# A change to a kernel

A Trainium2 kernel in raw Bass. Each change is traced through the code before it is run; then its result is given, and at the end why.

## The inputs

The reference program's inputs, by name, type and shape:

~~~text
L0_attn_x: float32 [8, 256, 128]
L0_attn_W_in: float32 [256, 128]
L0_attn_W_conv: float32 [128, 1, 4]
L0_attn_b_conv: float32 [128]
L0_attn_W_xproj: float32 [32, 128]
L0_attn_W_dt: float32 [128, 128]
L0_attn_b_dt: float32 [128]
L0_attn_A_log: float32 [128, 16]
L0_attn_ln_gamma: float32 [128]
L0_attn_ln_beta: float32 [128]
L0_attn_W_out: float32 [128, 128]
L0_attn_b_out: float32 [128]
L0_ffn_gate_w: float32 [8, 128]
L0_ffn_gate_up_w: float32 [8, 1024, 128]
L0_ffn_down_w: float32 [8, 128, 512]
~~~

## The kernel

This version passes the check below. Parts that the changes do not touch are left out, as marked.

~~~python
from contextlib import ExitStack
import concourse.bass as bass
from concourse import mybir
ALU = mybir.AluOpType
ACT = mybir.ActivationFunctionType
AX = mybir.AxisListType
F32 = mybir.dt.float32
F32R = mybir.dt.float32r
BF16 = mybir.dt.bfloat16
I32 = mybir.dt.int32
I16 = mybir.dt.int16
U32 = mybir.dt.uint32
P = 128
B, L, D = 8, 256, 128
T = B * L
C = T // P
GROUPS, GC = 4, C // 4
GT = GC * P
E, F, TOPK = 8, 512, 2
FC = F // P
J = TOPK * C
NT = (T * TOPK - E) // P + E
RING = 3
HEAD = 5
LOOPS = (NT - 1 - HEAD) // RING
GU = 2 * F
WCOLS = GU + FC * D
N = 16
TAPS = 4
PAD = TAPS
BLEN = L + PAD
EPS = 1e-5
BC_PARTS = 3
BCR = BC_PARTS * 2 * N
IN_BANK, Z_BANK, DT_BANK, BC_BANK, DECAY_BANK = 2, 4, 6, 7, 4
Y_BANK = (0, 1, 7, 6)
TURN_BANK = (0, 0, 0)
LOGITS_BANK = (2, 2, 2, 4)
ARRIVALS = 4
DVE_EXPERTS = (2, 3)
POOL_EXPERTS = tuple(e for e in range(E) if e not in DVE_EXPERTS)
ACT_GROUPS = 2
DVE_DELTAS = 3
SPARE_BANK = 5
LAG = 4
K_IOTA, K_TRI, K_CENTRE, K_IDENT = 0, P, 2 * P, 3 * P
K_TILE = 4 * P
K_BLOCK = K_TILE + C
K_P = K_BLOCK + J
K_SEL = K_P + 1
K_COLS = K_SEL + 2 * N
V_BCONV, V_BDT, V_GAMMA, V_BETA, V_CONV = 0, 1, 2, 3, 4
V_ALOG = V_CONV + TAPS
V_COLS = V_ALOG + N
M_INX, M_INZ, M_DT, M_OUT, M_BOUT, M_BC = 0, D, 2 * D, 3 * D, 4 * D, 5 * D
M_GATE = M_BC + BCR
M_COLS = M_GATE + E
assert GU == 2 * FC * D
assert HEAD + LOOPS * RING == NT - 1
def past(value):
    return not isinstance(value, int) or value > 0
def tile_steps(engine, step):
    for i in range(1, HEAD):
        step(i, i % RING)
    with engine.Fori(0, LOOPS) as m:
        for u in range(RING):
            step(m * RING + (HEAD + u), (HEAD + u) % RING)
    step(NT - 1, (NT - 1) % RING)
def macaron_block(nc, x_in, experts_in, consts_in, vectors_in, mats_in, out):
    with ExitStack() as ctx:
        def sb(name, shape, dt=F32):
            return ctx.enter_context(nc.sbuf_tensor(name, shape, dt))
        def sem(name):
            return ctx.enter_context(nc.semaphore(name))
        xn_dram = [nc.dram_tensor(f"xn_rows_{l}", (T, D), F32).ap() for l in range(2)]
        y_dram = [nc.dram_tensor(f"expert_rows_{l}", (TOPK * T, D), F32).ap() for l in range(2)]
        ps = ctx.enter_context(nc.psum_tensor("ps", [P, 8, 512], F32))
# ... lines 78 to 108 left out
        lg = sb("lg", [P, C, E])
        shared = sb("shared", [P, max(8 * GT, C * E * E + (T // GROUPS) * TOPK + 3 * J * NT // 2)])
        beats = shared[:, 0:C * E * E].rearrange("p (c e o) -> p c e o", c=C, e=E)
        rank = sb("rank", [P, C, E])
# ... lines 113 to 128 left out
        JP = J // GROUPS
# ... lines 130 to 156 left out
        ybuf = [rows.rearrange("p (k c d) -> p k c d", k=TOPK, c=GC) for rows in
                [ring_space[:, i * TOPK * GT:(i + 1) * TOPK * GT] for i in range(3)] + [gate[:, 0:TOPK * GT]]]
        arrival = [staging[:, 0, :], staging[:, 1, :], gate[:, 0:WCOLS],
                   hidden[:].rearrange("p r f -> p (r f)")]
        delta = xn[:].rearrange("p c d -> p (c d)")
        hc = shared[:, 0:4 * GT].rearrange("p (r t) -> p r t", r=4)
        silu = shared[:, 4 * GT:6 * GT].rearrange("p (r t) -> p r t", r=2)
        soft = shared[:, 0:4 * GT]
        c_row = shared[:, 4 * GT:8 * GT].rearrange("p (r t) -> p r t", r=4)
        bc = sb("bc", [P, T], BF16)
        bc_rest = hidden[0:2 * 2 * N, 2, :]
        rings = ring_space[:, 0:6 * GT].rearrange("p (r t) -> p r t", r=6)
        out_scaled = shared[:, 0:4 * GT].rearrange("p (q t) -> p q t", q=GROUPS)
        bx, hs = [rings[:, 0], rings[:, 1], gelu, hact], rings[:, 2:6]
        consts_in_s, vectors_in_s, mats_in_s = sem("consts_loaded"), sem("vectors_loaded"), sem("mats_loaded")
# ... lines 172 to 196 left out
        xz_done, silu_done, gate_ready = sem("xz_done"), sem("silu_done"), sem("gate_ready")
        proj_done, abs_done, exp_done, log_done = sem("proj_done"), sem("abs_done"), sem("exp_done"), sem("log_done")
        pos_done = sem("pos_done")
        dg_ready, bc_hi_done, bc_rest_done, bc_mid_done, bc_ready = (
            sem("dg_ready"), sem("bc_hi_done"), sem("bc_rest_done"), sem("bc_mid_done"), sem("bc_ready"))
        cb_added, decay_padded, delta_ready = sem("cb_added"), sem("decay_padded"), sem("delta_ready")
        pool_delta_ready, pool_dg_ready = sem("pool_delta_ready"), sem("pool_dg_ready")
        b_spread, c_spread, c_copied, decay_ready = sem("b_spread"), sem("c_spread"), sem("c_copied"), sem("decay_ready")
        bx_ready, h_ready, hc_ready, hc_summed = sem("bx_ready"), sem("h_ready"), sem("hc_ready"), sem("hc_summed")
# ... lines 206 to 209 left out
        def spread(ap, axis, shape):
            return ap.unsqueeze(axis).to_broadcast(shape)
        def batch_pair(q):
            return xnT[:, 2 * q:2 * q + 2, PAD:BLEN]
        def grp(g):
            return slice(g * GC, (g + 1) * GC)
        def wait_normalised(engine, s, g):
            if s == 2 and g >= ACT_GROUPS:
                engine.wait_ge(xn_last_ready, g - ACT_GROUPS + 1)
            else:
                engine.wait_ge(xn_ready, s * GROUPS + g + 1)
        def w_rest(engine, e, done):
            engine.wait_ge(w_hi_done, e + 1)
            come = arrival[e % ARRIVALS]
            engine.tensor_tensor(w_lo[:, e, :], come[:, 0:GU], w_hi[:, e, :].bitcast(F32), ALU.subtract)
            engine.tensor_tensor(w_down[:, e, :, 1, :], come[:, GU:WCOLS].rearrange("p (f d) -> p f d", f=FC),
                                 w_down[:, e, :, 0, :].bitcast(F32), ALU.subtract).then_inc(done, 1)
        block = ctx.enter_context(nc.Block())
        @block.sync
        def _(sp):
# ... lines 230 to 237 left out
            for l in range(2):
# ... lines 239 to 243 left out
                if l == 0:
                    for e in range(ARRIVALS, E):
                        before = e - ARRIVALS
                        sp.wait_ge(w_hi_done, before + 1)
                        if before in DVE_EXPERTS:
                            sp.wait_ge(w_lo_by_dve, DVE_EXPERTS.index(before) + 1)
                        else:
                            sp.wait_ge(w_lo_by_pool, POOL_EXPERTS.index(before) + 1)
                        sp.dma_start(arrival[e % ARRIVALS], experts_in[:, e, :]).then_inc(w_loaded[e % ARRIVALS], 16)
# ... lines 253 to 262 left out
        def _(pool):
            order = [0]
            def chain(ins):
                order[0] += 1
                ins.then_inc(pool_order, 1)
                pool.wait_ge(pool_order, order[0])
# ... lines 269 to 271 left out
            pool.memset(xnT[:, :, 0:PAD], 0.0).then_inc(xnT_padded, 1)
            chain(pool.memset(neg_half[:], -0.5))
            def rsqrt(s, g):
                v = grp(g)
                pool.wait_ge(var_ready, s * GROUPS + g + 1)
                pool.tensor_tensor(rstd[:, v], var_e[:, v], neg_half[:, v], ALU.pow).then_inc(rstd_ready, 1)
            def rsqrt_y(g):
                v = grp(g)
                pool.wait_ge(yvar_ready, g + 1)
                pool.tensor_tensor(yrstd[:, v], var_y[:, v], neg_half[:, v], ALU.pow).then_inc(yrstd_ready, 1)
            def ffn(l):
                t0 = l * NT
                def get(t):
                    r = t % RING
                    if t >= RING:
                        pool.wait_ge(x_turned, t0 + t - RING + 1)
                    pool.indirect_dma_start(
                        out=xg[:, r, :], out_offset=None, in_=xn_dram[l],
                        in_offset=bass.IndirectOffsetOnAxis(ap=get_i[:, t:t + 1].bitcast(U32), axis=0),
                        bounds_check=T - 1, oob_is_err=False).then_inc(gathered[r], 16)
                def put(t):
                    pool.wait_ge(y_ready, t0 + t + 1)
                    pool.indirect_dma_start(
                        out=y_dram[l], in_=ysb[:, t % RING, :], in_offset=None,
                        out_offset=bass.IndirectOffsetOnAxis(ap=put_i[:, t:t + 1].bitcast(U32), axis=0),
                        bounds_check=TOPK * T - 1, oob_is_err=False).then_inc(scattered[t % RING], 16)
# ... lines 298 to 309 left out
            def scale_experts(l, g):
                pool.wait_ge(y_loaded[g], 16 * TOPK * (l + 1))
                pool.tensor_tensor(ybuf[g][:, 1], ybuf[g][:, 1],
                                   spread(half_w[:, 1, grp(g)], 2, [P, GC, D]), ALU.mult).then_inc(y_scaled[1], 1)
            def mamba():
# ... lines 315 to 325 left out
                pool.wait_ge(cb_added, 1)
                for q in range(DVE_DELTAS, GROUPS):
                    cols = slice(q * GT, (q + 1) * GT)
                    pool.wait_ge(log_done, q + 1)
                    pool.wait_ge(pos_done, q + 1)
                    pool.tensor_tensor(delta[:, cols], delta[:, cols], soft[:, cols], ALU.add
                                       ).then_inc(pool_delta_ready, 1)
                    pool.wait_ge(pool_delta_ready, q - DVE_DELTAS + 1)
                    pool.tensor_tensor(gate[:, cols], gate[:, cols], delta[:, cols], ALU.mult).then_inc(pool_dg_ready, 1)
                    pool.wait_ge(pool_dg_ready, q - DVE_DELTAS + 1)
                def step(k, n, ring_new):
                    pool.wait_ge(h_ready, k + 1)
                    pool.wait_ge(c_copied, k + 1)
                    if not ring_new:
                        pool.wait_ge(hc_summed, k - 3)
                    pool.tensor_tensor(hc[:, n % 4, :], hs[:, n % 4, :], c_row[:, n % 4, :],
                                       ALU.mult).then_inc(hc_ready, 1)
# ... lines 343 to 361 left out
        def _(act):
            def copy_turned(s, g):
                act.wait_ge(xn_turned, s * GROUPS + g + 1)
                nc.scalar.copy(batch_pair(g), ps[:, TURN_BANK[s] + g % 2, :].rearrange("p (b t) -> p b t", b=2)
                               ).then_inc(xnT_ready, 1)
            order = [0]
            def normalise(g):
                act.wait_ge(shift_ready, g + 1)
                act.wait_ge(xn_stored[g], 16)
                for c in range(g * GC, (g + 1) * GC):
                    i = nc.scalar.activation(xn[:, c, :], x[:, c, :], ACT.Identity, bias=shift[:, c:c + 1],
                                             scale=rstd[:, c:c + 1])
                i.then_inc(xn_ready, 1)
            def scale_output(q):
                act.wait_ge(yrstd_ready, q + 1)
                act.wait_ge(out_done, q + 1)
                for c in range(GC):
                    i = nc.scalar.activation(out_scaled[:, q, c * P:(c + 1) * P], ps[:, 2 + q, c * P:(c + 1) * P],
                                             ACT.Copy, scale=yrstd[:, q * GC + c:q * GC + c + 1])
                i.then_inc(out_scaled_s, 1)
            def scale_experts(l, g):
                act.wait_ge(y_loaded[g], 16 * TOPK * (l + 1))
                for c in range(GC):
                    i = nc.scalar.activation(ybuf[g][:, 0, c, :], ybuf[g][:, 0, c, :], ACT.Copy,
                                             scale=half_w[:, 0, g * GC + c:g * GC + c + 1])
                i.then_inc(y_scaled[0], 1)
            def load_table(function, i):
                nc.scalar.activation(table_use[:, i:i + 1], consts[:, 0:1], function)
            def split_weights(e):
                act.wait_ge(w_loaded[e % ARRIVALS], 16 * (e // ARRIVALS + 1))
                come = arrival[e % ARRIVALS]
                nc.scalar.copy(w_hi[:, e, :], come[:, 0:GU])
                nc.scalar.copy(w_down[:, e, :, 0, :], come[:, GU:WCOLS].rearrange("p (f d) -> p f d", f=FC)
                               ).then_inc(w_hi_done, 1)
            def ffn(l):
# ... lines 397 to 400 left out
                def x_hi(t, r):
                    act.wait_ge(x_turned, t0 + t + 1)
                    if past(t0 + t - RING + 1):
                        act.wait_ge(up_done, t0 + t - RING + 1)
                    nc.scalar.copy(xT_hi[:, r, :], ps[:, 0, 0:P]).then_inc(xT_hi_done, 1)
                def act_gelu(t):
                    act.wait_ge(gate_done, t0 + t + 1)
                    if past(t0 + t):
                        act.wait_ge(hact_done, 2 * (t0 + t))
                    nc.scalar.activation(gelu, ps[:, 1, :], ACT.Gelu).then_inc(gelu_done, 1)
                def h_hi(t, r):
                    act.wait_ge(h_turned, t0 + t + 1)
                    if past(t0 + t - RING + 1):
                        act.wait_ge(down_done, t0 + t - RING + 1)
                    nc.scalar.copy(hT_hi[:, r, :], ps[:, 3, :]).then_inc(hT_hi_done, 1)
                def y_first(t):
                    act.wait_ge(down_done, t0 + t + 1)
                    if past(t0 + t):
                        act.wait_ge(y_ready, t0 + t)
                    nc.scalar.copy(ya[:], ps[:, 4, 0:D]).then_inc(ya_done, 1)
                def step(i, r):
                    if not (isinstance(i, int) and i == NT - 1):
                        x_hi(i + 1, (r + 1) % RING)
                    h_hi(i - 1, (r - 1) % RING)
                    act_gelu(i)
                    if not (isinstance(i, int) and i == 1):
                        y_first(i - 2)
                x_hi(0, 0)
                act_gelu(0)
                x_hi(1, 1)
                tile_steps(act, step)
                h_hi(NT - 1, (NT - 1) % RING)
                y_first(NT - 2)
                y_first(NT - 1)
            def mamba():
                def input_silu(q):
                    act.wait_ge(xz_done, q + 1)
                    if q >= 2:
                        act.wait_ge(gate_ready, q - 1)
                    nc.scalar.activation(silu[:, q % 2, :], ps[:, IN_BANK + q % 2, :], ACT.Silu,
                                         bias=vectors[:, V_BCONV:V_BCONV + 1]).then_inc(silu_done, 1)
                def split_bc(q):
                    cols = slice(q * GT, (q + 1) * GT)
                    act.wait_ge(proj_done, q + 1)
                    nc.scalar.copy(bc[0:BCR, cols], ps[0:BCR, BC_BANK, :]).then_inc(bc_hi_done, 1)
                    nc.scalar.activation(soft[:, cols], ps[:, DT_BANK, :], ACT.Abs,
                                         bias=vectors[:, V_BDT:V_BDT + 1]).then_inc(abs_done, 1)
                    act.wait_ge(bc_rest_done, q + 1)
                    nc.scalar.copy(bc[0:2 * 2 * N, cols], bc_rest).then_inc(bc_mid_done, 1)
                def exp_minus(cols, groups):
                    act.wait_ge(abs_done, groups)
                    nc.scalar.activation(soft[:, cols], soft[:, cols], ACT.Exp, scale=-1.0).then_inc(exp_done, 1)
                load_table(ACT.Silu, 0)
                for g in range(3):
                    scale_experts(0, g)
                for j in range(GROUPS + 2):
                    if j < GROUPS:
                        copy_turned(1, j)
                    if j + 3 < GROUPS:
                        scale_experts(0, j + 3)
                    if 1 <= j < GROUPS + 1:
                        input_silu(j - 1)
                    if j == GROUPS + 1:
                        exp_minus(slice(0, (GROUPS - 1) * GT), GROUPS - 1)
                    if j >= 2:
                        split_bc(j - 2)
                    if j == GROUPS:
                        load_table(ACT.Exp, 1)
                exp_minus(slice((GROUPS - 1) * GT, T), GROUPS)
                act.wait_ge(exp_done, 2)
                for q in range(GROUPS):
                    cols = slice(q * GT, (q + 1) * GT)
                    nc.scalar.activation(soft[:, cols], soft[:, cols], ACT.Ln, bias=1.0).then_inc(log_done, 1)
                def decay(q, n):
                    from_delta = delta[:, bass.ds(q * GT, GT)].rearrange("p (b t) -> p b t", b=2)[:, :, 1:L]
                    to = ps[:, DECAY_BANK + n % 2, :].rearrange("p (b t) -> p b t", b=2)[:, :, 1:L]
                    nc.scalar.activation(to, from_delta, ACT.Exp, scale=neg_a[:, n:n + 1]).then_inc(decay_ready, 1)
                def copy_c(k, n, first, ring_new):
                    act.wait_ge(c_spread, k + 1)
                    if not ring_new:
                        act.wait_ge(hc_ready, k - 3)
                    if not first:
                        act.wait_ge(h_ready, k)
                    nc.scalar.copy(c_row[:, n % 4, :], ps[:, 2 + n % 2, :]).then_inc(c_copied, 1)
                act.wait_ge(decay_padded, 1)
                act.wait_ge(delta_ready, 1)
                decay(0, 0)
                for n in range(N):
                    if n == N - 1:
                        act.wait_ge(delta_ready, DVE_DELTAS)
                        act.wait_ge(pool_delta_ready, GROUPS - DVE_DELTAS)
                    copy_c(n, n, n < 1, n < 4)
                    decay((n + 1) // N, (n + 1) % N)
                with act.Fori(1, GROUPS - 1) as q:
                    for n in range(N):
                        copy_c(q * N + n, n, False, False)
                        decay(q + (n + 1) // N, (n + 1) % N)
                for n in range(N):
                    copy_c((GROUPS - 1) * N + n, n, False, False)
                    if n + 1 < N:
                        decay(GROUPS - 1, n + 1)
            for g in range(GROUPS):
                copy_turned(0, g)
                if g:
                    split_weights(g - 1)
            for e in range(GROUPS - 1, E):
                split_weights(e)
            act.wait_ge(setup_mm, 1)
            nc.scalar.copy(conv_w[:].rearrange("p a b -> p (a b)"), ps[:, 5, :]).then_inc(setup_copied, 1)
            act.wait_ge(setup_mm, 2)
            nc.scalar.copy(out_w[:], ps[:, 6, 0:P]).then_inc(setup_copied, 1)
            nc.scalar.activation(neg_a[:], vectors[:, V_ALOG:V_ALOG + N], ACT.Exp).then_inc(act_order, 1)
            order[0] += 1
# ... lines 514 to 529 left out
        def _(pe):
            def keep_clock(n, bank=SPARE_BANK):
                for _ in range(n):
                    pe.matmul(ps[:, bank, :], ones_b[:], spread(ones_b[:], 1, [P, F // P, P]), start=True, stop=True)
            def turn_group(s, g):
                wait_normalised(pe, s, g)
                if g >= 2:
                    pe.wait_ge(xnT_ready, s * GROUPS + g - 1)
                for c in range(GC):
                    t = pe.transpose(ps[:, TURN_BANK[s] + g % 2, c * P:(c + 1) * P], xn[:, g * GC + c, :], ident)
                t.then_inc(xn_turned, 1)
            gu_hi, gu_lo = (w[:].rearrange("p e w -> p (e w)") for w in (w_hi, w_lo))
            dn_hi_lo = w_down[:].rearrange("p e f s d -> p (e f s d)")
            def split_product(acc, x_hi, x_lo, w_cols):
                pe.matmul(acc, x_hi, gu_hi[:, w_cols], start=True, stop=False)
                pe.matmul(acc, x_hi, gu_lo[:, w_cols], start=False, stop=False)
                return pe.matmul(acc, x_lo, gu_hi[:, w_cols], start=False, stop=True)
            def logits(l, g):
                pe.wait_ge(xnT_ready, 2 * l * GROUPS + g + 1)
                for c in range(GC):
                    at = 2 * g + c // 2, PAD + (c % 2) * P
                    m = pe.matmul(ps[:, LOGITS_BANK[g], (g * GC + c) * E:(g * GC + c + 1) * E],
                                  xnT[:, at[0], at[1]:at[1] + P], mats[:, M_GATE:M_GATE + E],
                                  start=True, stop=True)
                m.then_inc(logits_ready, 1)
# ... lines 555 to 569 left out
            def ffn(l):
                t0 = l * NT
                def turn_x(t, r, n):
                    pe.wait_ge(gathered[r], (l * (NT // RING) + n + 1) * 16)
                    if past(t0 + t):
                        pe.wait_ge(xT_ready, t0 + t)
                    pe.transpose(ps[:, 0, 0:P], xg[:, r, :], ident).then_inc(x_turned, 1)
                def gate_p(t, r):
                    pe.wait_ge(xT_ready, t0 + t + 1)
                    if past(t0 + t):
                        pe.wait_ge(gelu_done, t0 + t)
                    split_product(ps[:, 1, :], xT_hi[:, r, :], xT_lo[:, r, :],
                                  bass.ds(weights_at(r), F)).then_inc(gate_done, 1)
                def up_p(t, r):
                    if past(t0 + t):
                        pe.wait_ge(hact_done, 2 * (t0 + t))
                    split_product(ps[:, 2, :], xT_hi[:, r, :], xT_lo[:, r, :],
                                  bass.ds(weights_at(r) + F, F)).then_inc(up_done, 1)
                def turn_h(t):
                    if past(t0 + t):
                        pe.wait_ge(hT_ready, t0 + t)
                    for f in range(FC):
                        if f % 2 == 0:
                            pe.wait_ge(hact_done, 2 * (t0 + t) + f // 2 + 1)
                        m = pe.transpose(ps[:, 3, f * P:(f + 1) * P], hact[:, f * P:(f + 1) * P], ident)
                    m.then_inc(h_turned, 1)
                def down_p(t, r):
                    pe.wait_ge(hT_ready, t0 + t + 1)
                    if past(t0 + t):
                        pe.wait_ge(y_ready, t0 + t)
                    for f in range(FC):
                        w = weights_at(r) + 2 * f * D
                        pe.matmul(ps[:, 4, 0:2 * D], hT_hi[:, r, f * P:(f + 1) * P], dn_hi_lo[:, bass.ds(w, 2 * D)],
                                  start=(f == 0), stop=False, skip_group_check=True)
                        m = pe.matmul(ps[:, 4, 0:D], hT_lo[:, r, f * P:(f + 1) * P], dn_hi_lo[:, bass.ds(w, D)],
                                      start=False, stop=(f == FC - 1), skip_group_check=True)
                    m.then_inc(down_done, 1)
                def read_expert(t, r):
                    pe.reg_load(weights_reg[r], weights_i[0:1, bass.ds(t, 1)])
                def weights_at(r):
                    return pe.snap(weights_reg[r], min_val=0, max_val=(E - 1) * GU)
                pe.wait_ge(index_ready, l + 1)
                pe.wait_ge(w_lo_by_dve, len(DVE_EXPERTS))
                pe.wait_ge(w_lo_by_pool, len(POOL_EXPERTS))
                keep_clock(8)
                read_expert(0, 0)
                read_expert(1, 1)
# ... lines 617 to 620 left out
                def step(i, r):
                    after, before = (r + 1) % RING, (r + 1) % RING
                    if not (isinstance(i, int) and i == NT - 1):
                        n = (i + 1) // RING if isinstance(i, int) else turns_before(i, r)
                        turn_x(i + 1, after, n)
                    turn_h(i - 1)
                    gate_p(i, r)
                    up_p(i, r)
                    if not (isinstance(i, int) and i == 1):
                        down_p(i - 2, before)
                    if not (isinstance(i, int) and i == NT - 1):
                        read_expert(i + 1, after)
                def turns_before(i, r):
                    return loop_m[0] + (HEAD + (r - HEAD) % RING + 1) // RING
                loop_m = [None]
                for i in range(1, HEAD):
                    step(i, i % RING)
                with pe.Fori(0, LOOPS) as m:
                    loop_m[0] = m
                    for u in range(RING):
                        step(m * RING + (HEAD + u), (HEAD + u) % RING)
                step(NT - 1, (NT - 1) % RING)
                turn_h(NT - 1)
                down_p(NT - 2, (NT - 2) % RING)
                down_p(NT - 1, (NT - 1) % RING)
            def mamba():
                def through_w_in(q):
                    if q >= 2:
                        pe.wait_ge(gate_ready, q - 1)
                    pe.wait_ge(xnT_ready, GROUPS + q + 1)
                    for k in range(TAPS):
                        start = PAD - TAPS + 1 + k
                        pe.matmul(ps[:, IN_BANK + q % 2, :], conv_w[:, k, :], xnT[:, 2 * q:2 * q + 2, start:start + L],
                                  start=(k == 0), stop=(k == TAPS - 1))
                    pe.matmul(ps[:, Z_BANK + q % 2, :], mats[:, M_INZ:M_INZ + D], batch_pair(q),
                              start=True, stop=True).then_inc(xz_done, 1)
                def through_w_dt(q):
                    cols = slice(q * GT, (q + 1) * GT)
                    pe.wait_ge(gate_ready, q + 1)
                    if q:
                        pe.wait_ge(abs_done, q)
                        pe.wait_ge(pos_done, q)
                    pe.matmul(ps[0:BCR, BC_BANK, :], mats[:, M_BC:M_BC + BCR], gate[:, cols], start=True, stop=True)
                    pe.matmul(ps[:, DT_BANK, :], mats[:, M_DT:M_DT + D], gate[:, cols],
                              start=True, stop=True).then_inc(proj_done, 1)
                pe.wait_ge(x_moved, 1)
                keep_clock(7)
                for j in range(GROUPS + 2):
                    if 1 <= j < GROUPS + 1:
                        through_w_in(j - 1)
                    if j < GROUPS:
                        turn_group(1, j)
                    if j >= 2:
                        through_w_dt(j - 2)
                def spread_bc(q, n, first):
                    k = q * N + n
                    if not first:
                        pe.wait_ge(bx_ready, k - 1)
                    pe.matmul(ps[:, n % 2, :], sel_b[0:BCR, n:n + 1].to_broadcast([BCR, P]),
                              bc[0:BCR, bass.ds(q * GT, GT)], start=True, stop=True).then_inc(b_spread, 1)
                    if not first:
                        pe.wait_ge(c_copied, k - 1)
                    pe.matmul(ps[:, 2 + n % 2, :], sel_b[0:BCR, N + n:N + n + 1].to_broadcast([BCR, P]),
                              bc[0:BCR, bass.ds(q * GT, GT)], start=True, stop=True).then_inc(c_spread, 1)
                def sum_states(q, n, first):
                    k = q * N + n
                    pe.wait_ge(hc_ready, k + 1)
                    if n == 0 and not first:
                        pe.wait_ge(yT_ready, q)
                    pe.matmul(ps[:, 6, :], ident, hc[:, n % 4, :], start=(n == 0), stop=(n == N - 1)
                              ).then_inc(hc_summed, 1)
                pe.wait_ge(bc_ready, GROUPS)
                for n in range(LAG):
                    spread_bc(0, n, n < 2)
                for n in range(N):
                    sum_states(0, n, True)
                    spread_bc((n + LAG) // N, (n + LAG) % N, False)
                with pe.Fori(1, GROUPS - 1) as q:
                    for n in range(N):
                        sum_states(q, n, False)
                        spread_bc(q + (n + LAG) // N, (n + LAG) % N, False)
                def y_rows(q):
                    pe.wait_ge(yT_ready, q + 1)
                    for c in range(GC):
                        m = pe.transpose(ps[:, Y_BANK[q], c * P:(c + 1) * P], y_chunk(q, c), ident)
                    m.then_inc(y_turned, 1)
                def through_w_out(q):
                    for c in range(GC):
                        m = pe.matmul(ps[:, 2 + q, c * P:(c + 1) * P], y_chunk(q, c), out_w[:], start=True, stop=True)
                    m.then_inc(out_done, 1)
                def y_chunk(q, c):
                    return xnT[:, 2 * q + c // 2, PAD + (c % 2) * P:PAD + (c % 2 + 1) * P]
                for n in range(N):
                    if n == N - 1:
                        pe.wait_ge(bx_ready, GROUPS * N)
                        for q in range(GROUPS - 1):
                            y_rows(q)
                        pe.wait_ge(c_copied, GROUPS * N)
                        through_w_out(0)
                        through_w_out(1)
                    sum_states(GROUPS - 1, n, False)
                    if n + LAG < N:
                        spread_bc(GROUPS - 1, n + LAG, False)
                pe.wait_ge(h_ready, GROUPS * N)
                through_w_out(2)
                y_rows(GROUPS - 1)
                through_w_out(3)
                for g in range(GROUPS + 1):
                    if g < GROUPS:
                        turn_group(2, g)
                    if g:
                        logits(1, g - 1)
            weights_reg = [pe.alloc_register(f"weights_{r}") for r in range(RING)]
            pe.wait_ge(consts_in_s, 16)
            pe.wait_ge(xnT_padded, 1)
# ... lines 736 to 753 left out
        def _(dve):
            order = [0]
            def chain(ins):
                order[0] += 1
                ins.then_inc(dve_order, 1)
                dve.wait_ge(dve_order, order[0])
            def statistics(rows, g, ready_sem, var=var_e):
                for c in range(GC):
                    i = dve.bn_stats(stats[:, g * GC + c, :], rows(c))
                chain(i)
                for c in range(GC):
                    i = dve.bn_aggr(mv[:, g * GC + c, :], stats[:, g * GC + c, :])
                chain(i)
                dve.tensor_scalar(var[:, grp(g)], mv[:, grp(g), 1], EPS, None, ALU.add).then_inc(ready_sem, 1)
            def input_statistics(g):
                statistics(lambda c: x[:, g * GC + c, :], g, var_ready)
            def normalise(s, g):
                dve.wait_ge(rstd_ready, s * GROUPS + g + 1)
                if s:
                    dve.wait_ge(xn_stored[g], 16)
                for c in range(g * GC, (g + 1) * GC):
                    i = dve.tensor_scalar(xn[:, c, :], x[:, c, :], mv[:, c, 0:1], rstd[:, c:c + 1],
                                          ALU.subtract, ALU.mult)
                i.then_inc(xn_last_ready if s == 2 else xn_ready, 1)
            def mean_shift(g):
                dve.wait_ge(rstd_ready, 2 * GROUPS + g + 1)
                dve.scalar_tensor_tensor(out=shift[:, grp(g)], in0=mv[:, grp(g), 0], scalar=-1.0, in1=rstd[:, grp(g)],
                                         op0=ALU.mult, op1=ALU.mult).then_inc(shift_ready, 1)
            def route(l):
                for part in (slice(0, C - GC), slice(C - GC, C)):
                    n = part.stop - part.start
                    dve.wait_ge(logits_ready, l * GROUPS + part.stop // GC)
                    if part.start == 0:
                        dve.memset(shared[:, 0:C * E * E].rearrange("p (c o) -> p c o", c=C)[:, :, 0:E * E:E + 1], 0.0)
                    chain(dve.tensor_copy(lg[:, part, :].rearrange("p c e -> p (c e)"),
                                          ps[:, LOGITS_BANK[part.stop // GC - 1], part.start * E:part.stop * E]))
                    for e in range(E):
# ... lines 791 to 793 left out
                        if e < E - 1:
                            i = dve.tensor_tensor(beats[:, part, e, e + 1:E], lg[:, part, e + 1:E],
                                                  lg[:, part, e:e + 1].to_broadcast([P, n, E - 1 - e]), ALU.is_gt)
                    chain(i)
                    chain(dve.tensor_reduce(rank[:, part], beats[:, part], AX.X, ALU.add))
                dve.tensor_scalar(picked[:, 0:C, :], rank[:], 2.0, None, ALU.is_lt).then_inc(picked_ready, 1)
                dve.tensor_scalar(top[:, 0], rank[:], 0.0, None, ALU.is_equal)
                chain(dve.tensor_scalar(top[:, 1], rank[:], 1.0, None, ALU.is_equal))
                chain(dve.tensor_tensor(prod[:], top[:], spread(lg[:], 1, [P, TOPK, C, E]), ALU.mult))
                chain(dve.tensor_reduce(lsel[:], prod[:], AX.X, ALU.add))
                dve.tensor_tensor(ldiff[:], lsel[:, 1], lsel[:, 0], ALU.subtract).then_inc(ldiff_ready, 1)
                dve.wait_ge(prefix_ready, l + 1)
                counts = ps[:, 3, C * E:(C + 1) * E]
                chain(dve.tensor_tensor(over[:], spread(counts, 2, [P, E, C]),
                                        spread(consts[:, K_TILE:K_TILE + C], 1, [P, E, C]), ALU.is_gt))
                chain(dve.tensor_reduce(ntile[:], over[:], AX.X, ALU.add))
                chain(dve.tensor_tensor_scan(tile_end[:], ones_f[:], ntile[:], 0.0, ALU.mult, ALU.add))
                chain(dve.tensor_tensor(base[:], tile_end[:], ntile[:], ALU.subtract))
                chain(dve.scalar_tensor_tensor(out=slot[:], in0=spread(base[:], 1, [P, C, E]), scalar=float(P),
                                               in1=ps[:, 3, 0:C * E].rearrange("p (c e) -> p c e", e=E),
                                               op0=ALU.mult, op1=ALU.add))
                chain(dve.tensor_tensor(prod[:], top[:], spread(slot[:], 1, [P, TOPK, C, E]), ALU.mult))
                with nc.allow_low_precision(reason="one term of the sum is not 0, and it is a whole number"):
                    chain(dve.tensor_reduce(slot_i[:].rearrange("p (k c) -> p k c", k=TOPK), prod[:], AX.X, ALU.add))
                dve.tensor_scalar(slot_row[:], slot_i[:], P - 1, None, ALU.bitwise_and)
                chain(dve.tensor_scalar(slot_tile[:], slot_i[:], -P, None, ALU.bitwise_and))
                def blocks(ap, n):
                    return spread(ap.rearrange("p (g j) -> p g j", j=JP), 2, [P, GROUPS, n, JP])
                chain(dve.tensor_tensor(in_tile[:], spread(tile_x[:], 1, [P, GROUPS, NT, JP]), blocks(slot_tile[:], NT),
                                        ALU.is_equal))
                dve.tensor_tensor(ids_rhs[:, 0], in_tile[:], blocks(block_b[:], NT), ALU.mult)
                dve.tensor_scalar(ids_rhs[:, 1], in_tile[:], consts[:, K_P:K_P + 1], None, ALU.mult)
                for g in range(GROUPS):
                    if l or g >= 2:
                        dve.wait_ge(onehot_used, l * GROUPS + g - 1)
                    dve.tensor_tensor(in_row[:, g % 2], iota_x[:],
                                      spread(slot_row[:, g * JP:(g + 1) * JP], 1, [P, P, JP]),
                                      ALU.is_equal).then_inc(onehot_ready, 1)
                chain(dve.tensor_tensor(le_end[:], spread(consts[:, K_IOTA:K_IOTA + NT], 2, [P, NT, E]),
                                        spread(tile_end[:], 1, [P, NT, E]), ALU.is_ge))
                chain(dve.tensor_reduce(exp_f[:], le_end[:], AX.X, ALU.add))
                dve.tensor_scalar(weights_i[:], exp_f[:], float(E - 1), float(GU), ALU.min, ALU.mult)
                dve.wait_ge(e2_ready, l + 1)
                chain(dve.tensor_scalar(den[:], e2[:], 1.0, None, ALU.add))
                chain(dve.reciprocal(den[:], den[:]))
                dve.tensor_scalar(half_w[:, 0], den[:], 0.5, None, ALU.mult)
                chain(dve.tensor_tensor(half_w[:, 1], den[:], e2[:], ALU.mult))
                chain(dve.tensor_scalar(half_w[:, 1], half_w[:, 1], 0.5, None, ALU.mult))
                dve.wait_ge(onehot_used, (l + 1) * GROUPS)
                chain(dve.tensor_copy(ids[:], ps[:, 4, 0:NT]))
                chain(dve.scalar_tensor_tensor(out=put_f[:], in0=ids[:], scalar=float(P), in1=ps[:, 4, NT:2 * NT],
                                               op0=ALU.mult, op1=ALU.add))
                chain(dve.tensor_scalar(put_i[:], put_f[:], float((J + 1) * P), None, ALU.add))
                dve.tensor_scalar(get_i[:], put_i[:], T - 1, None, ALU.bitwise_and).then_inc(index_ready, 1)
            def ffn(l):
                t0 = l * NT
                def x_lo(t, r):
                    dve.wait_ge(xT_hi_done, t0 + t + 1)
                    if past(t0 + t - RING + 1):
                        dve.wait_ge(up_done, t0 + t - RING + 1)
                    dve.tensor_tensor(xT_lo[:, r, :], ps[:, 0, 0:P], xT_hi[:, r, :].bitcast(F32),
                                      ALU.subtract).then_inc(xT_ready, 1)
                def h_act(t):
                    dve.wait_ge(up_done, t0 + t + 1)
                    dve.wait_ge(gelu_done, t0 + t + 1)
                    if past(t0 + t):
                        dve.wait_ge(h_turned, t0 + t)
                    for half in (slice(0, F // 2), slice(F // 2, F)):
                        dve.tensor_tensor(hact[:, half], ps[:, 2, half], gelu[:, half], ALU.mult).then_inc(hact_done, 1)
                def h_lo(t, r):
                    dve.wait_ge(hT_hi_done, t0 + t + 1)
                    if past(t0 + t - RING + 1):
                        dve.wait_ge(down_done, t0 + t - RING + 1)
                    dve.tensor_tensor(hT_lo[:, r, :], ps[:, 3, :], hT_hi[:, r, :].bitcast(F32),
                                      ALU.subtract).then_inc(hT_ready, 1)
                def y_sum(t, r, n):
                    dve.wait_ge(ya_done, t0 + t + 1)
                    if past(l * (NT // RING) + n):
                        dve.wait_ge(scattered[r], (l * (NT // RING) + n) * 16)
                    dve.tensor_tensor(ysb[:, r, :], ps[:, 4, D:2 * D], ya[:], ALU.add).then_inc(y_ready, 1)
                def step(i, r, m=None):
                    if not (isinstance(i, int) and i == NT - 1):
                        x_lo(i + 1, (r + 1) % RING)
                    h_lo(i - 1, (r - 1) % RING)
                    h_act(i)
                    if not (isinstance(i, int) and i == 1):
                        n = (i - 2) // RING if m is None else m + (HEAD + (r - HEAD) % RING - 2) // RING
                        y_sum(i - 2, (r - 2) % RING, n)
                x_lo(0, 0)
                h_act(0)
                x_lo(1, 1)
                for i in range(1, HEAD):
                    step(i, i % RING)
                with dve.Fori(0, LOOPS) as m:
                    for u in range(RING):
                        step(m * RING + (HEAD + u), (HEAD + u) % RING, m)
                step(NT - 1, (NT - 1) % RING)
                h_lo(NT - 1, (NT - 1) % RING)
                y_sum(NT - 2, (NT - 2) % RING, (NT - 2) // RING)
                y_sum(NT - 1, (NT - 1) % RING, (NT - 1) // RING)
            def add_experts(l, g):
                for k in range(TOPK):
                    dve.wait_ge(y_scaled[k], l * GROUPS + g + 1)
                    i = dve.tensor_tensor(x[:, grp(g), :], x[:, grp(g), :], ybuf[g][:, k], ALU.add)
                    if k == 0:
                        chain(i)
                i.then_inc(x_moved, 1)
                dve.wait_ge(x_moved, l * GROUPS + g + 1)
            def mamba():
                def gate_product(q):
                    dve.wait_ge(silu_done, q + 1)
                    dve.tensor_tensor(gate[:, q * GT:(q + 1) * GT], ps[:, Z_BANK + q % 2, :], silu[:, q % 2, :],
                                      ALU.mult).then_inc(gate_ready, 1)
                def split_bc(q):
                    cols = slice(q * GT, (q + 1) * GT)
                    dve.wait_ge(bc_hi_done, q + 1)
                    if q:
                        dve.wait_ge(bc_ready, q)
                    dve.tensor_tensor(bc_rest, ps[0:2 * 2 * N, BC_BANK, :], bc[0:2 * 2 * N, cols],
                                      ALU.subtract).then_inc(bc_rest_done, 1)
                    dve.wait_ge(abs_done, q + 1)
                    dve.tensor_scalar(delta[:, cols], ps[:, DT_BANK, :], vectors[:, V_BDT:V_BDT + 1], 0.0,
                                      ALU.add, ALU.max).then_inc(pos_done, 1)
                    dve.wait_ge(bc_mid_done, q + 1)
                    dve.tensor_tensor(bc[0:2 * N, cols], bc_rest[0:2 * N, :], bc[0:2 * N, cols],
                                      ALU.subtract).then_inc(bc_ready, 1)
                for g in range(3):
                    add_experts(0, g)
                    if g == 1:
                        normalise(1, 0)
                    input_statistics(g)
                for j in range(GROUPS + 2):
                    if j + 1 < GROUPS:
                        normalise(1, j + 1)
                    if j + 3 < GROUPS:
                        add_experts(0, j + 3)
                        input_statistics(j + 3)
                    if 1 <= j < GROUPS + 1:
                        gate_product(j - 1)
                    if j == GROUPS:
                        dve.wait_ge(gate_ready, GROUPS)
                        for bank in range(2):
                            i = dve.memset(ps[:, DECAY_BANK + bank, 0:GT:L], 0.0)
                        i.then_inc(decay_padded, 1)
                    if j >= 2:
                        split_bc(j - 2)
                for q in range(DVE_DELTAS):
                    cols = slice(q * GT, (q + 1) * GT)
                    dve.wait_ge(log_done, q + 1)
                    dve.tensor_tensor(delta[:, cols], delta[:, cols], soft[:, cols], ALU.add).then_inc(delta_ready, 1)
                    dve.wait_ge(delta_ready, q + 1)
                    dve.tensor_tensor(gate[:, cols], gate[:, cols], delta[:, cols], ALU.mult).then_inc(dg_ready, 1)
                def y_add(q):
                    dve.wait_ge(hc_summed, (q + 1) * N)
                    at = xnT[:, bass.ds(q * 2, 2), PAD:BLEN]
                    dve.tensor_tensor(at, ps[:, 6, :].rearrange("p (b t) -> p b t", b=2), at,
                                      ALU.add).then_inc(yT_ready, 1)
                def b_times_input(q, n, ring_new=False):
                    dve.wait_ge(b_spread, q * N + n + 1)
                    if not ring_new:
                        dve.wait_ge(h_ready, q * N + n - 3)
                    dve.tensor_tensor(bx[n % 4], ps[:, n % 2, :], gate[:, bass.ds(q * GT, GT)],
                                      ALU.mult).then_inc(bx_ready, 1)
                def scan(q, n, first):
                    k = q * N + n
                    dve.wait_ge(bx_ready, k + 1)
                    dve.wait_ge(decay_ready, k + 1)
                    if not first:
                        dve.wait_ge(hc_ready, k - 3)
                    dve.tensor_tensor_scan(hs[:, n % 4, :], ps[:, DECAY_BANK + n % 2, :], bx[n % 4], 0.0,
                                           ALU.mult, ALU.add).then_inc(h_ready, 1)
                dve.wait_ge(dg_ready, 1)
                b_times_input(0, 0, True)
                for n in range(N):
                    if n == N - 1:
                        dve.wait_ge(dg_ready, DVE_DELTAS)
                        dve.wait_ge(pool_dg_ready, GROUPS - DVE_DELTAS)
                    b_times_input((n + 1) // N, (n + 1) % N, n + 1 < 4)
                    scan(0, n, n < 4)
                with dve.Fori(1, GROUPS - 1) as q:
                    for n in range(N):
                        b_times_input(q + (n + 1) // N, (n + 1) % N)
                        scan(q, n, False)
                        if n == 1:
                            y_add(q - 1)
                for n in range(N):
                    if n + 1 < N:
                        b_times_input(GROUPS - 1, n + 1)
                    scan(GROUPS - 1, n, False)
                    if n == 1:
                        y_add(GROUPS - 2)
                def y_statistics(q):
                    dve.wait_ge(y_turned, q + 1)
                    statistics(lambda c: ps[:, Y_BANK[q], c * P:(c + 1) * P], q, yvar_ready, var_y)
                def add_output(q):
                    dve.wait_ge(out_scaled_s, q + 1)
                    dve.tensor_tensor(x[:, grp(q), :].rearrange("p c d -> p (c d)"),
                                      x[:, grp(q), :].rearrange("p c d -> p (c d)"), out_scaled[:, q],
                                      ALU.add).then_inc(out_added, 1)
                    dve.wait_ge(out_added, q + 1)
                y_statistics(0)
                y_statistics(1)
                y_add(GROUPS - 1)
                y_statistics(2)
                y_statistics(3)
                dve.wait_ge(cb_added, 1)
                for q in range(GROUPS):
                    add_output(q)
                    input_statistics(q)
                    if 1 <= q <= ACT_GROUPS:
                        mean_shift(q - 1)
                for g in range(ACT_GROUPS, GROUPS):
                    normalise(2, g)
            dve.wait_ge(consts_in_s, 16)
            dve.tensor_copy(tri_b[:], consts[:, K_TRI:K_TRI + P])
            dve.tensor_copy(sel_b[:], consts[:, K_SEL:K_SEL + 2 * N])
            for g in range(GROUPS):
                dve.wait_ge(x_loaded[g], 16)
                input_statistics(g)
                if g:
# ... lines 1014 to 1037 left out
_INS = ["x_rows", "experts", "consts", "vectors", "mats"]
# ... lines 1039 to 1051 left out
def kernel(**inputs):
# ... lines 1053 to 1071 left out
    args = [nc.dram_tensor(f"in_{k}", arrays[k].shape, mybir.dt.from_np(arrays[k].dtype), kind="ExternalInput").ap()
            for k in _INS]
    args.append(nc.dram_tensor("out_rows", (P, C, D), F32, kind="ExternalOutput").ap())
# ... lines 1075 to 1078 left out
~~~

## The check

Each version is built for the chip and then run in the instruction-level simulator with its race detector on. The run must end, and the outputs must be finite and agree with the reference within bounds. A version can fail by a data race, a semaphore race, a deadlock, NaN or inf, wrong values, a read of memory that it has not written, or a refusal by the build. The simulator fills memory that was never written with NaN and refuses most reads of bytes that still belong to an earlier tile.

## Change 1, to the kernel above

~~~diff
--- before.py
+++ after.py
@@ -442,11 +442,13 @@
                 def split_bc(q):
                     cols = slice(q * GT, (q + 1) * GT)
                     act.wait_ge(proj_done, q + 1)
-                    nc.scalar.copy(bc[0:BCR, cols], ps[0:BCR, BC_BANK, :]).then_inc(bc_hi_done, 1)
+                    if q < GROUPS - 1:
+                        nc.scalar.copy(bc[0:BCR, cols], ps[0:BCR, BC_BANK, :]).then_inc(bc_hi_done, 1)
                     nc.scalar.activation(soft[:, cols], ps[:, DT_BANK, :], ACT.Abs,
                                          bias=vectors[:, V_BDT:V_BDT + 1]).then_inc(abs_done, 1)
-                    act.wait_ge(bc_rest_done, q + 1)
-                    nc.scalar.copy(bc[0:2 * 2 * N, cols], bc_rest).then_inc(bc_mid_done, 1)
+                    if q < GROUPS - 1:
+                        act.wait_ge(bc_rest_done, q + 1)
+                        nc.scalar.copy(bc[0:2 * 2 * N, cols], bc_rest).then_inc(bc_mid_done, 1)
                 def exp_minus(cols, groups):
                     act.wait_ge(abs_done, groups)
                     nc.scalar.activation(soft[:, cols], soft[:, cols], ACT.Exp, scale=-1.0).then_inc(exp_done, 1)
@@ -458,11 +460,13 @@
                         copy_turned(1, j)
                     if j + 3 < GROUPS:
                         scale_experts(0, j + 3)
+                    if j == GROUPS:
+                        split_bc(j - 2)
                     if 1 <= j < GROUPS + 1:
                         input_silu(j - 1)
                     if j == GROUPS + 1:
                         exp_minus(slice(0, (GROUPS - 1) * GT), GROUPS - 1)
-                    if j >= 2:
+                    if j >= 2 and j != GROUPS:
                         split_bc(j - 2)
                     if j == GROUPS:
                         load_table(ACT.Exp, 1)
@@ -665,13 +669,16 @@
                               start=True, stop=True).then_inc(proj_done, 1)
                 pe.wait_ge(x_moved, 1)
                 keep_clock(7)
-                for j in range(GROUPS + 2):
-                    if 1 <= j < GROUPS + 1:
+                for j in range(GROUPS + 1):
+                    if j == GROUPS:
+                        through_w_dt(j - 2)
+                    if j >= 1:
                         through_w_in(j - 1)
                     if j < GROUPS:
                         turn_group(1, j)
-                    if j >= 2:
+                    if 2 <= j < GROUPS:
                         through_w_dt(j - 2)
+                through_w_dt(GROUPS - 1)
                 def spread_bc(q, n, first):
                     k = q * N + n
                     if not first:
@@ -692,6 +699,7 @@
                 pe.wait_ge(bc_ready, GROUPS)
                 for n in range(LAG):
                     spread_bc(0, n, n < 2)
+                keep_clock(9, BC_BANK)
                 for n in range(N):
                     sum_states(0, n, True)
                     spread_bc((n + LAG) // N, (n + LAG) % N, False)
@@ -906,15 +914,23 @@
                                       ALU.mult).then_inc(gate_ready, 1)
                 def split_bc(q):
                     cols = slice(q * GT, (q + 1) * GT)
-                    dve.wait_ge(bc_hi_done, q + 1)
+                    if q == GROUPS - 1:
+                        dve.wait_ge(proj_done, q + 1)
+                        chain(dve.tensor_copy(bc[0:BCR, cols], ps[0:BCR, BC_BANK, :]))
+                    else:
+                        dve.wait_ge(bc_hi_done, q + 1)
                     if q:
                         dve.wait_ge(bc_ready, q)
                     dve.tensor_tensor(bc_rest, ps[0:2 * 2 * N, BC_BANK, :], bc[0:2 * 2 * N, cols],
                                       ALU.subtract).then_inc(bc_rest_done, 1)
+                    if q == GROUPS - 1:
+                        dve.wait_ge(bc_rest_done, q + 1)
+                        chain(dve.tensor_copy(bc[0:2 * 2 * N, cols], bc_rest))
                     dve.wait_ge(abs_done, q + 1)
                     dve.tensor_scalar(delta[:, cols], ps[:, DT_BANK, :], vectors[:, V_BDT:V_BDT + 1], 0.0,
                                       ALU.add, ALU.max).then_inc(pos_done, 1)
-                    dve.wait_ge(bc_mid_done, q + 1)
+                    if q < GROUPS - 1:
+                        dve.wait_ge(bc_mid_done, q + 1)
                     dve.tensor_tensor(bc[0:2 * N, cols], bc_rest[0:2 * N, :], bc[0:2 * N, cols],
                                       ALU.subtract).then_inc(bc_ready, 1)
                 for g in range(3):
@@ -928,6 +944,8 @@
                     if j + 3 < GROUPS:
                         add_experts(0, j + 3)
                         input_statistics(j + 3)
+                    if j == GROUPS:
+                        split_bc(j - 2)
                     if 1 <= j < GROUPS + 1:
                         gate_product(j - 1)
                     if j == GROUPS:
@@ -935,12 +953,14 @@
                         for bank in range(2):
                             i = dve.memset(ps[:, DECAY_BANK + bank, 0:GT:L], 0.0)
                         i.then_inc(decay_padded, 1)
-                    if j >= 2:
+                    if j >= 2 and j != GROUPS:
                         split_bc(j - 2)
-                for q in range(DVE_DELTAS):
+                def add_delta(q):
                     cols = slice(q * GT, (q + 1) * GT)
                     dve.wait_ge(log_done, q + 1)
                     dve.tensor_tensor(delta[:, cols], delta[:, cols], soft[:, cols], ALU.add).then_inc(delta_ready, 1)
+                def gate_delta(q):
+                    cols = slice(q * GT, (q + 1) * GT)
                     dve.wait_ge(delta_ready, q + 1)
                     dve.tensor_tensor(gate[:, cols], gate[:, cols], delta[:, cols], ALU.mult).then_inc(dg_ready, 1)
                 def y_add(q):
@@ -962,6 +982,8 @@
                         dve.wait_ge(hc_ready, k - 3)
                     dve.tensor_tensor_scan(hs[:, n % 4, :], ps[:, DECAY_BANK + n % 2, :], bx[n % 4], 0.0,
                                            ALU.mult, ALU.add).then_inc(h_ready, 1)
+                add_delta(0)
+                gate_delta(0)
                 dve.wait_ge(dg_ready, 1)
                 b_times_input(0, 0, True)
                 for n in range(N):
@@ -970,6 +992,10 @@
                         dve.wait_ge(pool_dg_ready, GROUPS - DVE_DELTAS)
                     b_times_input((n + 1) // N, (n + 1) % N, n + 1 < 4)
                     scan(0, n, n < 4)
+                    if n % 4 == 1 and n // 4 + 1 < DVE_DELTAS:
+                        add_delta(n // 4 + 1)
+                    if n % 4 == 3 and n // 4 + 1 < DVE_DELTAS:
+                        gate_delta(n // 4 + 1)
                 with dve.Fori(1, GROUPS - 1) as q:
                     for n in range(N):
                         b_times_input(q + (n + 1) // N, (n + 1) % N)
~~~

### Trace

1. The diff, hunk by hunk.
 - ACT `split_bc`: for q = 3 the copies to `bc` (incrementing `bc_hi_done`, `bc_mid_done`) and the wait on `bc_rest_done` go; `Abs` stays.
 - ACT loop: at j = 4, `split_bc(2)` moves ahead of `input_silu(3)`.
 - PE loop: at j = 4, `through_w_dt(2)` moves ahead of `through_w_in(3)`; `through_w_dt(3)` follows the loop. Banks 2 to 7.
 - PE: `keep_clock(9, BC_BANK)` after the first four `spread_bc`. Bank 7.
 - DVE `split_bc`: for q = 3 it does the two `bc` copies itself, on `dve_order`.
 - DVE loop: `split_bc(2)` moves ahead of `gate_product(3)`.
 - DVE deltas: the loop becomes `add_delta` and `gate_delta`. Group 0 comes before the scans, groups 1 and 2 inside the first n loop. Touches `delta`, `soft`, `gate`, `delta_ready`, `dg_ready`.

2. Counts on the bc semaphores. ACT now brings `bc_hi_done` and `bc_mid_done` to 3 each. The printed waits are `dve.wait_ge(bc_hi_done, q + 1)` and `dve.wait_ge(bc_mid_done, q + 1)`, both now in branches for q < 3, so at most 3. `bc_rest_done` and `bc_ready` still reach 4, and PE's `pe.wait_ge(bc_ready, GROUPS)` is met. The counts agree.

3. Data of DVE `split_bc(3)`. `dve.wait_ge(proj_done, q + 1)` waits for 4, then rows 0:96 of bank 7 go to `bc` in bf16, chained. The subtraction fills `bc_rest` for rows 0:64, and `dve.wait_ge(bc_rest_done, q + 1)` precedes the copy of it to `bc[0:64]`, which is chained again. The last subtraction leaves rows 0:32. Rows 64:96 hold the high part, 32:64 the middle, 0:32 the rest.
 Could `bc_rest` still be in use for group 2? DVE waited on `bc_mid_done` 3 (ACT's read) and on `bc_ready` 3 (its own), so it is free. VectorE may read PSUM, and the narrow bf16 output is in SBUF, where the Trainium skill's PSUM write rule does not apply. `chain` counts two more increments at Python time, outside any hardware loop, so its values match.

4. Does the j = 4 reordering deadlock? PE `through_w_dt(2)` needs `gate_ready` 3, `abs_done` 2 and `pos_done` 2. These come from `gate_product(2)`, ACT `split_bc(1)` and DVE `split_bc(1)`, all at j = 3. PE then gives `proj_done` 3. ACT `split_bc(2)` copies; DVE subtracts and gives `bc_rest_done` 3; ACT gives `bc_mid_done` 3.
 PE's `through_w_in(3)` needs `gate_ready` 2 and `xnT_ready` 8, and the latter comes from `copy_turned(1, 3)` at j = 3. Then `input_silu(3)`, `gate_product(3)` and `gate_ready` 4 follow, and `through_w_dt(3)` can go with `abs_done` 3 and `pos_done` 3. No cycle.

5. Bank 7 for `keep_clock(9, BC_BANK)`. The readers of bank 7 in `split_bc` are ACT's high copies for groups 0 to 2 and DVE's copy and subtractions. `bc_ready` 4 comes after all of them: DVE waits for each `bc_hi_done`, and each final subtraction follows its own reads. PE holds that wait before the nine matmuls. The next use of bank 7 is `y_rows(2)`, by PE with a new start. Bank 5, the default, is a decay bank here and is not used. The matmuls close their own groups before `sum_states` opens one in bank 6, whose last readers (`Abs`, `pos_done`) precede `bc_ready` 4 as well.

6. First trips of the new delta schedule. `DVE_DELTAS` is 3. Before the loop come `add_delta(0)` and `gate_delta(0)`. At n = 1, 1 % 4 == 1 and 1 // 4 + 1 = 1, so `add_delta(1)` runs. At n = 3 it is `gate_delta(1)`, at n = 5 `add_delta(2)`, at n = 7 `gate_delta(2)`. At n = 9 the index is 3, so nothing. At n = 15 the waits want `dg_ready` 3, `delta_ready` 3 on ACT, and one Pool increment each; all are reached.
 Consumers of `delta` and `gate` for group 1 are `decay(1, 0)` and `b_times_input(1, 0)`, both behind those n = 15 waits. So outputs of the delta work are in time.

7. Are its inputs still there at n = 1 and n = 5? `add_delta(q)` reads `soft[:, cols]`, and `soft = shared[:, 0:4 * GT]`. With C = 16 and GC = 4, GT is 512. Group 1 is columns 512:1024 of `shared`, group 2 is 1024:1536.
 The same columns have a second name: `hc = shared[:, 0:4 * GT].rearrange("p (r t) -> p r t", r=4)`. Slot 1 of `hc` is 512:1024, slot 2 is 1024:1536.

8. Who writes `hc`, and when? Pool's step: `pool.wait_ge(h_ready, k + 1)`, `pool.wait_ge(c_copied, k + 1)`, and then `pool.tensor_tensor(hc[:, n % 4, :], hs[:, n % 4, :], c_row[:, n % 4, :], ALU.mult)`.
 For k = 1 that asks for `h_ready` 2 and `c_copied` 2. `h_ready` 2 is the increment of `scan(0, 1)`. On DVE, `add_delta(1)` is issued after `scan(0, 1)`, so this increment says nothing of the later read. `c_copied` 2 comes from ACT, whose chain goes through `c_spread` and, at the start, `delta_ready` 1. It does not include `delta_ready` 2.
 Before the change, all three DVE deltas were ahead of the first scan, so `h_ready` 1 covered their reads of `soft`. The moved code loses that order.

9. Does anything else order them? Pool earlier waits for `cb_added`, `log_done`, `pos_done`, `pool_delta_ready` and `pool_dg_ready`, none incremented by `add_delta(1)`. The calls of Pool's `step` are partly left out (mamba), so a further wait around them cannot be read. If one held Pool's first steps for `delta_ready` 3, DVE's `scan(0, 4)` would wait for `hc_ready` 1 before reaching `add_delta(2)`, and the kernel would stop instead. The printed step has no such wait, and the diff leaves Pool's code unaltered.

10. Group 2. `hc[:, 2, :]` is written at k = 2 after `h_ready` 3, from `scan(0, 2)`. `add_delta(2)` comes after `scan(0, 5)`, which waits for `hc_ready` only up to 2, that is slots 0 and 1. So slot 2 is also unordered with the read of 1024:1536, and Pool would usually have overwritten it by then, giving a wrong `delta` for group 2. Group 0 is safe: `add_delta(0)` and its wait precede `scan(0, 0)`. Group 3 is safe too: Pool reads `soft` itself and waits for that instruction's `pool_delta_ready` before its steps.

11. Weighing. The bc takeover, reordering and clock matmuls close. The fault is `add_delta(1)` reading `soft` 512:1024 on DVE while Pool writes `hc[:, 1, :]` to the same bytes, with no semaphore between, and likewise group 2. The missing order exists on every schedule, so the race detector should report it before values are compared. Wrong values would be the consequence behind it; a deadlock would need an unseen Pool wait. The forecast is a data race.

Verdict before the run: it fails with a data race (chance of passing: 4 in 100).

### Result

The version failed with a data race.

~~~text
RaceCondition: Single-core race (core 0)
WRITE(shared) without proper synchronization with prior op READ(shared) which is DVE instruction #418, but this WRITE is only synchronized with DVE instructions through #417.
Prior Instruction I-4468 : DVE TensorTensor wait:S[log_done]>=2 out=[dt.float32@xn_set+512:[[2048, 128], [1, 512]]] in=[dt.float32@xn_set+512:[[2048, 128], [1, 512]], dt.float32@shared_set+512:[[4096, 128], [1, 512]]] op=AluOpType.add  update:S[delta_ready]++1
Current Instruction I-501 :  PL TensorTensor wait:S[c_copied]>=2 out=[dt.float32@shared_set+512:[[4096, 128], [1, 512]]] in=[dt.float32@staging_set+1536:[[3072, 128], [1, 512]], dt.float32@shared_set+2560:[[4096, 128], [1, 512]]] op=AluOpType.mult  update:S[hc_ready]++1
~~~

## Trying a fix

Steps 7 and 8 found it: DVE I-4468, waiting `log_done` 2, is `add_delta(1)` reading `shared` 512; Pool I-501 writes `hc` slot 1 there. `add_delta(1)` must precede `scan(0, 1)`, and `add_delta(2)` precede `scan(0, 2)`; placing them there keeps the interleaving without a new wait.

~~~diff
--- before.py
+++ after.py
@@ -993,6 +993,6 @@
                     b_times_input((n + 1) // N, (n + 1) % N, n + 1 < 4)
                     scan(0, n, n < 4)
-                    if n % 4 == 1 and n // 4 + 1 < DVE_DELTAS:
-                        add_delta(n // 4 + 1)
+                    if n + 1 < DVE_DELTAS:
+                        add_delta(n + 1)
                     if n % 4 == 3 and n // 4 + 1 < DVE_DELTAS:
                         gate_delta(n // 4 + 1)
~~~

Pool's write at k = 1 waits for `h_ready` 2 and at k = 2 for 3; those increments now follow `add_delta(1)` and `add_delta(2)` in the DVE queue. `log_done` 3 does not depend on any scan, and `gate_delta` at n = 3 and n = 7 still waits for its sum. Counts stay the same. The remaining risk is a hidden second fault in the reordered `bc` work or on a left-out line, which the trace makes unlikely. Chance of passing: 90 in 100.

The patched version passed the check.

The run confirms that the reordered reads of `soft` pass with the rest of the change; the patched version was not run on a chip. The patch cures the fault and adds no wait. It gives up the later places of two sums: `add_delta(1)` moves from n = 1 to n = 0, and `add_delta(2)` from n = 5 to n = 1. The products stay at n = 3 and n = 7. No hunk was tested alone.

## Why change 1 failed

The rule comes from the code and the message: a DVE read is covered if it is, or precedes on DVE, a compute instruction whose increment the writer awaits, directly or through a chain of waits on other engines. Before the change, the place of all DVE sums ahead of the first scan gave that order.

A chip is exposed too: the Trainium skill's architecture page says engines run in parallel and synchronize only through semaphores, so a late DVE read would take Pool's product into `delta` (not run).

The trace in hindsight. The trace reached the real cause. Steps 7 and 8 decided it, and both hold.

Step 9's doubt about an unseen Pool wait on the left-out mamba lines is settled for k = 1: the reported write reached the checker with no such order. Step 10 is false where it calls slot 2 unordered with the read of group 2, and step 11 repeats it with "likewise group 2". At n = 5 DVE issues `b_times_input(0, 6)`, which waits for `b_spread` 7, before `scan(0, 5)` and `add_delta(2)`. PE issues that `spread_bc(0, 6)` after `sum_states(0, 2)`, which waits for `hc_ready` 3, the increment of Pool's write at k = 2. So that write always comes before the read, not "usually": group 2 is no race but a wrong value on every schedule, because `add_delta(2)` adds Pool's product in place of `soft`. No run reported this second fault. The patched version does not have it, since there `add_delta(2)` precedes `scan(0, 2)`.

To carry over. When a compute instruction's read is moved past a producer's semaphore increment, list every other name laid over the bytes it reads, and check that each later writer waits, directly or through a chain of waits, for an increment made by the read itself or by a compute instruction or an explicit drain after it on the same engine. An order in the other direction, write before read, removes the race but leaves a wrong value.
